# Two transformer layers: attention, token-shift feed-forward, attention, gated feed-forward

A Trainium2 kernel in raw Bass for eight cores, and a series of changes to it. Each change is traced through the code, then its result is given.

Each core carries two sequences of 2048 tokens by 1024 channels through three phases: `phase_a1`, `PhaseA2` and `PhaseB`. The PE does the matrix products into PSUM. ACT applies norms, exponentials and other functions, DVE does statistics and elementwise work, POOL adds residuals, and SP and POOL issue the DMAs, for weights and for small rings of SBUF tiles. `Rings.turn` normalizes a tile into `h`, transposes it through the PE and copies it into a channel-major buffer such as `h0`, `hx` or `h2`, while `tr3` transposes the already normalized `ht` into `h3` in the same way. Ordering is explicit: each engine and each DMA slot has a `Line` semaphore, an emitted instruction yields a token, and `wait` makes a queue wait for it. `after`, `tick` and `until` delay or pull forward parts of the emission so that the engines overlap.

## The inputs

The reference program's inputs, by name, type and shape, before any split over the cores:

~~~text
L0_attn_X: float32 [16, 2048, 1024]
L0_attn_Wq: float32 [1024, 1024]
L0_attn_bq: float32 [1024]
L0_attn_Wk: float32 [1024, 1024]
L0_attn_bk: float32 [1024]
L0_attn_Wv: float32 [1024, 1024]
L0_attn_bv: float32 [1024]
L0_ffn_W_r: float32 [1024, 1024]
L0_ffn_W_k: float32 [1024, 1024]
L0_ffn_W_v: float32 [1024, 1024]
L0_ffn_mu_r: float32 [1024]
L0_ffn_mu_k: float32 [1024]
L1_attn_Wq: float32 [1024, 1024]
L1_attn_Wk: float32 [1024, 1024]
L1_attn_Wv: float32 [1024, 1024]
L1_attn_Wpost: float32 [1024, 1024]
L1_ffn_w_gate: int32 [3072, 1024]
L1_ffn_w_up: int32 [3072, 1024]
L1_ffn_w_down: int32 [1024, 3072]
~~~

## The kernel

This version passes the check below. Parts that the changes do not touch are left out, as marked.

~~~python
import numpy as np
import concourse.bass as bass
import concourse.mybir as mybir
from concourse.bass_utils import run_bass_kernel_spmd
F32 = mybir.dt.float32
BF16 = mybir.dt.bfloat16
I32 = mybir.dt.int32
AF = mybir.ActivationFunctionType
ALU = mybir.AluOpType
AX = mybir.AxisListType
NSEQ = 2
S = 2048
D = 1024
DC = 8
NT = 16
NG = 4
TG = 512
HC = 24
EPS = 1e-5
SILU_EPS = EPS * (2.0 * 127.0 ** 3) ** 2
KB = 1024
U = 0.22
class Line:
    def __init__(self, nc, name, eng=None):
        self.name = name
        self.sem = nc.alloc_semaphore(name)
        self.n = 0
        self.e = eng
        self.seen = {}
    def wait(self, *toks):
        for t in toks:
            if t is None:
                continue
            src, val = t
            if val > self.seen.get(src.name, 0):
                self.e.wait_ge(src.sem, val)
                self.seen[src.name] = val
    def inc(self, ins):
        ins.then_inc(self.sem, 1)
        self.n += 1
        return (self, self.n)
    def dma(self, ins):
        ins.then_inc(self.sem, 16)
        self.n += 16
        return (self, self.n)
    def tok(self):
        return (self, self.n)
class Build:
# ... lines 49 to 61 left out
    def sb(self, name, cols, dt):
        size = cols * (4 if dt in (F32, I32) else 2)
        t = self.nc.alloc_sbuf_tensor_at(name, [128, cols], dt, offset=self.off)
        self.off += (size + 31) // 32 * 32
        assert self.off <= 229368, (name, self.off)
        return t
    def slot(self, name):
        if name not in self.slots:
            self.slots[name] = Line(self.nc, name)
        return self.slots[name]
    def engines(self):
        return (self.PE, self.ACT, self.DVE, self.POOL)
    def act(self, *a, **k):
        return self.ACT.inc(self.nc.scalar.activation(*a, **k))
    def after(self, us, fn):
        self.order += 1
        self.queue.append((self.now + us, self.order, fn))
        self.queue.sort(key=lambda q: q[:2])
    def tick(self, us):
        self.now += us
        if self.inside:
            return
        self.inside = True
        while self.queue and self.queue[0][0] <= self.now:
            self.queue.pop(0)[2]()
        self.inside = False
    def until(self, table, key):
        while key not in table:
            self.queue.pop(0)[2]()
        return table[key]
    def drain(self):
        while self.queue:
            self.queue.pop(0)[2]()
class Norm:
    RING = 8
    def __init__(self, B, name, eps):
        self.B, self.eps = B, eps
        self.t = B.sb(name, 18 * self.RING, F32)
        self.done = [None] * self.RING
        self.n = 0
    def stats(self, src, ready):
        B = self.B
        v = B.nc.vector
        j = self.n % self.RING
        self.n += 1
        c = lambda a, n=1: self.t[:, j * 18 + a: j * 18 + a + n]
        B.DVE.wait(*ready)
        B.DVE.wait(self.done[j])
        B.DVE.inc(v.bn_stats(c(0, 6), src[:, 0:512]))
        t = B.DVE.inc(v.bn_stats(c(6, 6), src[:, 512:1024]))
        B.DVE.wait(t)
        return j, c, B.DVE.inc(v.bn_aggr(c(12, 2), c(0, 12)))
    def root(self, c, var, t, by=None):
        B = self.B
# ... lines 116 to 128 left out
    def run(self, src, ready):
        j, c, t = self.stats(src, ready)
        sc, bi, t = self.root(c, c(13), t)
        return j, sc, bi, t
def consts(B):
# ... lines 134 to 145 left out
    P = B.POOL
# ... lines 147 to 161 left out
    B.t_const = P.inc(g.iota(B.cnt16[:], [[-128, NT]], base=2047, channel_multiplier=-1,
                             allow_small_or_imprecise_dtypes=True))
def transpose_tile(B, src, bank, dst, ready, bank_free, dst_free):
    nc = B.nc
    B.PE.wait(*ready)
    B.PE.wait(bank_free, B.t_const)
    for c in range(DC):
        ins = nc.tensor.transpose(bank[:, c * 128:(c + 1) * 128], src[:, c * 128:(c + 1) * 128], B.ident[:])
    t_pe = B.PE.inc(ins)
    B.DVE.wait(t_pe)
    B.DVE.wait(*dst_free)
    t = B.DVE.inc(nc.vector.tensor_copy(dst, bank.rearrange("p (c d) -> p c d", d=128)))
    B.tick(1.1)
    return t_pe, t
class Rings:
    def __init__(self, B):
        self.B = B
        self.xa = [B.sb(f"r_xa{i}", D, F32) for i in range(3)]
        self.xt = [B.sb(f"r_xt{i}", D, F32) for i in range(4)]
        self.o = [B.sb(f"r_o{i}", D, F32) for i in range(3)]
        self.h = [B.sb(f"r_h{i}", D, BF16) for i in range(2)]
        self.xa_list = []
        self.xt_list = []
        self.xa_tok, self.xt_tok = {}, {}
        self.xa_done, self.xt_done, self.o_done, self.h_done = {}, {}, {}, {}
        self.o_n = self.h_n = 0
        self.pt_free = None
    def load_xa(self, n):
        if n >= len(self.xa_list) or n in self.xa_tok:
            return
        B = self.B
        src, need = self.xa_list[n]
        if n >= 3:
            B.SP.wait(B.until(self.xa_done, n - 3))
        if need is not None:
            B.SP.wait(B.until(*need))
        self.xa_tok[n] = B.slot(f"dXa{n % 3}").dma(B.nc.sync.dma_start(out=self.xa[n % 3][:], in_=src))
    def load_xt(self, n):
        if n >= len(self.xt_list) or n in self.xt_tok:
            return
        B = self.B
        src, need = self.xt_list[n]
        if n >= 4:
            B.SP.wait(B.until(self.xt_done, n - 4))
        if need is not None:
            B.SP.wait(B.until(*need))
        self.xt_tok[n] = B.slot(f"dXt{n % 4}").dma(B.nc.sync.dma_start(out=self.xt[n % 4][:], in_=src))
    def take_o(self):
        n = self.o_n
        self.o_n += 1
        return n, self.o[n % 3], (self.B.until(self.o_done, n - 3) if n >= 3 else None)
    def turn(self, norm, src, ready, dst, dst_free, lag, then, used):
        B = self.B
        j, sc, bi, t = norm.run(src, ready)
        def apply():
            n = self.h_n
            self.h_n += 1
            h = self.h[n % 2]
            B.ACT.wait(t, B.until(self.h_done, n - 2) if n >= 2 else None)
            B.ACT.wait(*ready)
            ta = norm.done[j] = B.act(h[:], src[:], AF.Identity, scale=sc, bias=bi)
            used(ta, sc, bi, j, t)
            def flip():
                self.h_done[n], td = transpose_tile(B, h, B.p_t[:], dst, [ta], self.pt_free, dst_free())
                self.pt_free = td
                then(td)
            B.after(2.2, flip)
        B.after(lag, apply)
def phase_a1(B, W, SCR, R, A2):
    nc = B.nc
    PE, ACT, DVE, POOL, SP = B.PE, B.ACT, B.DVE, B.POOL, B.SP
    v, g, y = nc.vector, nc.gpsimd, nc.sync
    B.off = B.w0
    wv = B.sb("a_wv", DC * D, BF16)
    mm = B.sb("a_m", DC * D, BF16)
    o1 = B.off
    wqT = B.sb("a_wqT", DC * D, BF16)
    wkT = B.sb("a_wkT", DC * D, BF16)
    B.off = o1
    h0b = B.sb("a_h0b", DC * S, BF16)
    h0a = B.sb("a_h0a", DC * S, BF16)
    h0 = [h0a, h0b]
    B.off = B.e1
    gs = [B.sb(f"a_g{i}", DC * TG, BF16) for i in range(2)]
    es = [B.sb(f"a_e{i}", S, BF16) for i in range(2)]
    bvb = B.sb("a_bv", D, F32)
    bqk = B.sb("a_bqk", 16, F32)
    bqkb = B.sb("a_bqkb", 16, BF16)
    bpr = B.sb("a_bpr", 8, F32)
    bbs = B.sb("a_bbs", 2, F32)
    uw = B.sb("a_u", 8, F32)
    wb = B.sb("a_w", 8, BF16)
    cq = B.sb("a_cq", 16, F32)
    sm = B.sb("a_sm", 8 * 4, F32)
    pre = Norm(B, "a_pre", EPS)
    post = Norm(B, "a_post", EPS)
    assert B.off <= B.e2
    p_s = B.ps[:, 0:2048]
    p_v = B.ps[:, 2048:3072]
    p_g = B.p_n[:]
    tile = lambda T: W["x"][T // NT, (T % NT) * 128:(T % NT + 1) * 128, :]
    st_tok = B.x1_tok
    R.xa_list += [(tile(T), None) for T in range(32)] + A2.lists
    R.xt_list += [(tile(T), None) for T in range(32)] + A2.lists
    for T in range(3):
        R.load_xa(T)
    ls = B.slot("dBias")
    ls.dma(y.dma_start(out=bqk[:], in_=W["l0_bqk"]))
    t_b = ls.dma(y.dma_start(out=bvb[:], in_=W["l0_bvb"]))
    w_tok = {}
    for nm, dst in (("l0_wqT", wqT), ("l0_wkT", wkT), ("l0_wv", wv)):
        w_tok[nm] = B.slot("d" + nm).dma(g.dma_start(
            out=dst[:].rearrange("p (c d) -> p c d", d=D),
            in_=W[nm].rearrange("(c p) d -> p c d", p=128)))
    h_done = {}
    t_wfree = {}
    t_sc = {}
    g_ev = {}
    def prep(T):
        s, i = divmod(T, NT)
        R.load_xa(T)
        dst = h0[s][:].rearrange("p (c s) -> p c s", s=S)[:, :, i * 128:(i + 1) * 128]
        def used(ta, sc, bi, j, t):
            R.xa_done[T] = ta
            R.load_xa(T + 3)
        R.turn(pre, R.xa[T % 3], [R.xa_tok[T]], dst, lambda: [t_wfree[0]] if s else [], 3.6,
               lambda t: h_done.__setitem__(T, t), used)
    for T in range(8):
        prep(T)
        B.tick(5.0)
    B.drain()
    DVE.wait(t_b)
    DVE.inc(v.tensor_copy(bqkb[:], bqk[:]))
    t = DVE.inc(v.tensor_tensor(bpr[:], bqk[:, 0:8], bqk[:, 8:16], op=ALU.mult))
    DVE.wait(t)
    t_bb = DVE.inc(v.tensor_reduce(bbs[:, 1:2], bpr[:], axis=AX.X, op=ALU.add))
    ev = [None, None, None, None]
    PE.wait(w_tok["l0_wqT"], w_tok["l0_wkT"])
    n = 0
    for dc in range(DC):
        for half in range(2):
            b = n % 4
            PE.wait(ev[b])
            for jc in range(DC):
                ins = nc.tensor.matmul(
                    p_s[:, b * 512:(b + 1) * 512],
                    wqT[:, jc * D + dc * 128: jc * D + (dc + 1) * 128],
                    wkT[:, jc * D + half * 512: jc * D + (half + 1) * 512],
                    start=(jc == 0), stop=(jc == DC - 1))
            t = PE.inc(ins)
            dst = mm[:, dc * D + half * 512: dc * D + (half + 1) * 512]
            src = p_s[:, b * 512:(b + 1) * 512]
            if n % 2:
# ... lines 315 to 322 left out
    for e8 in range(8):
        for jc in range(DC):
            nc.tensor.matmul(p_g[:, e8:e8 + 1], wkT[:, jc * D + e8 * 128: jc * D + (e8 + 1) * 128],
                             bqkb[:, jc:jc + 1], start=(jc == 0), stop=(jc == DC - 1))
    for e8 in range(8):
        for jc in range(DC):
            ins = nc.tensor.matmul(p_g[:, 8 + e8:9 + e8], wqT[:, jc * D + e8 * 128: jc * D + (e8 + 1) * 128],
                                   bqkb[:, 8 + jc:9 + jc], start=(jc == 0), stop=(jc == DC - 1))
    t_wfree[0] = PE.inc(ins)
    PE.wait(B.t_const)
    t = PE.inc(nc.tensor.matmul(p_g[:, 16:17], B.onesf[:], bbs[:, 1:2], start=True, stop=True))
    DVE.wait(t)
    DVE.inc(v.tensor_copy(uw[:], p_g[:, 0:8]))
    DVE.inc(v.tensor_copy(wb[:], p_g[:, 8:16]))
    t_uw = DVE.inc(v.tensor_copy(bbs[:, 0:1], p_g[:, 16:17]))
    gb = [p_g, p_v[:, 0:512], p_v[:, 512:1024]]
    gb_free = [t_uw, None, None]
    s_free = None
    n_gb = 0
    cq_tok = {}
    def g_chunk(G, oc):
        nonlocal n_gb
        s, gi = divmod(G, NG)
        b = n_gb % 3 if G == 0 else 0
        n_gb += 1
        PE.wait(gb_free[b], *t_m)
        PE.wait(B.until(h_done, 4 * G + 3))
        for dc in range(DC):
            ins = nc.tensor.matmul(
                gb[b], mm[:, dc * D + oc * 128: dc * D + (oc + 1) * 128],
                h0[s][:, dc * S + gi * TG: dc * S + (gi + 1) * TG], start=(dc == 0), stop=(dc == DC - 1))
        t = PE.inc(ins)
        ACT.wait(t, t_uw)
        if G >= 2:
            ACT.wait(t_sc[4 * (G - 2) + 3])
        gb_free[b] = g_ev[(G, oc)] = B.act(gs[G % 2][:, oc * TG:(oc + 1) * TG], gb[b], AF.Identity,
                                           bias=uw[:, oc:oc + 1])
        B.g_done = t
        B.tick(8 * U)
    def w_col(G):
        s, gi = divmod(G, NG)
        PE.wait(gb_free[0], t_uw)
        for ti in range(4):
            i = 4 * gi + ti
            for dc in range(DC):
                ins = nc.tensor.matmul(p_g[:, ti:ti + 1], h0[s][:, dc * S + i * 128: dc * S + (i + 1) * 128],
                                       wb[:, dc:dc + 1], start=(dc == 0), stop=(dc == DC - 1))
        t = PE.inc(ins)
        DVE.wait(t, t_uw)
        if G >= 2:
            DVE.wait(B.until(ov_tok, 4 * (G - 2) + 3))
        for k, sign in ((0, -1.0), (8, 1.0)):
            gb_free[0] = cq_tok[G] = DVE.inc(v.tensor_scalar(
# ... lines 376 to 386 left out
    def tile_step(T):
# ... lines 388 to 413 left out
        if T >= 4:
            DVE.wait(B.until(ov_tok, T - 4))
        t = DVE.inc(v.tensor_tensor(p_s[:, ncols - 128: ncols], p_s[:, ncols - 128: ncols], B.cmask[:], op=ALU.add))
        DVE.wait(t)
# ... lines 418 to 421 left out
        def expo():
            nonlocal s_free
            ACT.wait(t_c4)
            s_free = ACT.inc(nc.scalar.activation(es[T % 2][:, 0:ncols], p_s[:, 0:ncols], AF.Exp, scale=1.0 / 32,
                                                  bias=c(2), accum_out=c(3)))
            res["em"] = B.act(c(4), c(2), AF.Exp, bias=nc0)
        def sums():
            DVE.wait(s_free, res["em"])
            t = DVE.inc(v.scalar_tensor_tensor(c(5), B.cnt16[:, i:i + 1], c(4), c(3), op0=ALU.mult, op1=ALU.add))
            DVE.wait(t)
            res["r"] = DVE.inc(v.reciprocal(c(7), c(5)))
# ... lines 433 to 437 left out
        else:
            A2.k_half(0, 2 * ti)
        PE.wait(w_tok["l0_wv"], *v_free)
        for dc in range(DC):
            for half in range(2):
# ... lines 443 to 448 left out
        ko, o, t_of = R.take_o()
        DVE.wait(t, t_b, t_of)
        t = DVE.inc(v.tensor_tensor(o[:], p_v[:], bvb[:], op=ALU.add))
        v_free = [t]
        j, cc, t_st = post.stats(o, [t])
        B.tick(16 * U)
        def root():
# ... lines 456 to 462 left out
            def apply():
                ACT.wait(t, t_st)
                ta = post.done[j] = B.act(o[:], o[:], AF.Identity, scale=sc, bias=bi)
                def add():
                    x = R.xt[T % 4]
                    POOL.wait(ta, R.xt_tok[T])
                    tp = R.o_done[ko] = POOL.inc(g.tensor_tensor(x[:], x[:], o[:], op=ALU.add))
                    SP.wait(tp)
                    R.xt_done[T] = st_tok[T] = B.slot(f"dX1s{T % 4}").dma(
                        y.dma_start(out=SCR["x1"][s, i * 128:(i + 1) * 128, :], in_=x[:]))
                B.after(1.5, add)
# ... lines 474 to 481 left out
    for T in range(32):
# ... lines 483 to 491 left out
        if T == 28:
            A2.xr_free = t_sc[27]
            A2.mix(0, "r", 0.0)
    A2.load("l1_wv", [B.v_done])
    A2.load("l1_wq", [t_sc[31], B.v_done])
    A2.load("l1_wk", [t_sc[31], B.v_done])
    return dict(s=s_free, v=v_free, g=gb_free[0], sc=t_sc[31])
class PhaseA2:
    def __init__(self, B, W, SCR, R):
        self.B, self.W, self.SCR, self.R = B, W, SCR, R
        B.off = B.w0
        self.wv = B.sb("b_wv", DC * D, BF16)
        self.fr = B.sb("b_fr", DC * D, BF16)
        self.wq = B.sb("b_wq", DC * D, BF16)
        self.wk = B.sb("b_wk", DC * D, BF16)
        self.fk = B.sb("b_fk", DC * D, BF16)
        self.fv = B.sb("b_fv", DC * D, BF16)
        B.off = B.e1
        self.xr = B.sb("b_xr", DC * TG, BF16)
        self.h2 = B.sb("b_h2", DC * TG, BF16)
        self.th = B.sb("b_th", D, F32)
        self.vs = [B.sb(f"b_vs{i}", D, BF16) for i in range(2)]
        self.post = Norm(B, "b_post", 4.0 * EPS)
        self.pre2 = Norm(B, "b_pre2", EPS)
        B.off = B.e2
        self.hx = B.sb("b_hx", DC * 520, BF16)
        self.xk = B.sb("b_xk", DC * TG, BF16)
        self.ka = B.sb("b_ka", DC * TG, BF16)
        self.dd = [B.sb(f"b_d{i}", TG, BF16) for i in range(2)]
        self.t2 = [B.sb(f"b_t{i}", D, BF16) for i in range(4)]
        self.mu = B.sb("b_mu", 16, F32)
        self.nq = B.sb("b_nq", 2 * 16, F32)
        self.nx = B.sb("b_nx", 32, F32)
        self.pre = Norm(B, "b_pre", EPS)
        self.hx3 = self.hx[:].rearrange("p (c s) -> p c s", s=520)
        self.dst = {"f0_wkT": self.fk, "f0_wrT": self.fr, "f0_wvT": self.fv,
                    "l1_wq": self.wq, "l1_wk": self.wk, "l1_wv": self.wv}
        self.w_tok = {}
        self.t2_free = [[] for _ in range(4)]
        self.t2_n = 0
        self.carry = None
        self.tr1 = {}
        self.tr2 = {}
        self.mixk, self.mixr = {}, {}
        self.k_pe, self.r_pe, self.kv_pe, self.v_pe = {}, {}, {}, {}
        self.ka_tok = {}
        self.xr_free = None
        self.pair_free = [[], [], []]
        self.n_pair = 0
        self.pn_free = None
        self.th_free = None
        self.vs_free = [None, None]
        self.x2_tok = {}
        self.kh_free = None
        self.qk_red = {}
        tile = lambda T: SCR["x1"][T // NT, (T % NT) * 128:(T % NT + 1) * 128, :]
        self.lists = [(tile(T), (B.x1_tok, T)) for T in range(32)]
        self.t_mu = B.slot("dMu").dma(B.nc.sync.dma_start(out=self.mu[:], in_=W["f0_mu"]))
    def load(self, nm, need):
        B = self.B
        B.POOL.wait(*need)
        self.w_tok[nm] = B.slot("d" + nm).dma(B.nc.gpsimd.dma_start(
            out=self.dst[nm][:].rearrange("p (c d) -> p c d", d=D),
            in_=self.W[nm].rearrange("(c p) d -> p c d", p=128)))
    def t2_take(self):
        k = self.t2_n % 4
        self.t2_n += 1
        return k
    def prep1(self, G, ti):
        B, R = self.B, self.R
        v = B.nc.vector
        T = 4 * G + ti
        n = 32 + T
        R.load_xa(n)
        dst = self.hx3[:, :, 8 + ti * 128: 8 + (ti + 1) * 128]
        def carry():
            if ti == 0:
                if G:
                    B.DVE.wait(B.until(self.mixr, G - 1), self.mixk[G - 1])
                if G % 4 == 0:
                    B.DVE.inc(v.memset(self.hx3[:, :, 7:8], 0.0))
                else:
                    B.DVE.inc(v.tensor_copy(self.hx3[:, :, 7:8], self.hx3[:, :, 519:520]))
                self.carry = B.DVE.tok()
            return [self.carry]
        def used(ta, sc, bi, j, t):
            R.xa_done[n] = ta
            R.load_xa(n + 3)
        R.turn(self.pre, R.xa[n % 3], [R.xa_tok[n]], dst, carry, 4.2, lambda t: self.tr1.__setitem__(T, t), used)
    def mix(self, G, which, gap):
        B = self.B
        v = B.nc.vector
        base, dst = (8, self.xk) if which == "k" else (0, self.xr)
        def piece(c):
            B.DVE.wait(self.t_mu, B.until(self.tr1, 4 * G + 3), self.carry)
            if which == "k":
                B.DVE.wait(self.k_pe.get((G - 1, 7)))
            else:
                B.DVE.wait(self.xr_free)
            h1 = self.hx[:, c * 520 + 8: c * 520 + 520]
            hp = self.hx[:, c * 520 + 7: c * 520 + 519]
            d = self.dd[c % 2]
            t = B.DVE.inc(v.tensor_tensor(d[:], h1, hp, op=ALU.subtract))
            B.DVE.wait(t)
            t = B.DVE.inc(v.scalar_tensor_tensor(dst[:, c * TG:(c + 1) * TG], d[:],
                                                 self.mu[:, base + c: base + c + 1], hp, op0=ALU.mult, op1=ALU.add))
            if c == DC - 1:
                (self.mixk if which == "k" else self.mixr)[G] = t
        for c in range(DC):
            if gap:
                B.after(c * gap, lambda c=c: piece(c))
            else:
                piece(c)
    def chunk(self, out, w, oc, act):
        nc = self.B.nc
        for dc in range(DC):
            ins = nc.tensor.matmul(out, w[:, dc * D + oc * 128: dc * D + (oc + 1) * 128],
                                   act[:, dc * TG:(dc + 1) * TG], start=(dc == 0), stop=(dc == DC - 1))
        return self.B.PE.inc(ins)
    def rows(self, out, w, half, act, ti):
        nc = self.B.nc
        for dc in range(DC):
            ins = nc.tensor.matmul(out, act[:, dc * TG + ti * 128: dc * TG + (ti + 1) * 128],
                                   w[:, dc * D + half * 512: dc * D + (half + 1) * 512],
                                   start=(dc == 0), stop=(dc == DC - 1))
        return self.B.PE.inc(ins)
    def k_half(self, G, oc):
        B = self.B
        B.PE.wait(self.kh_free, B.g_free(), B.until(self.mixk, G), self.w_tok["f0_wkT"])
        t = self.k_pe[(G, oc)] = self.chunk(B.p_n[:], self.fk, oc, self.xk)
        k = self.t2_take()
# ... lines 623 to 630 left out
    def pair(self):
        i = self.n_pair % 3
        self.n_pair += 1
        return i, self.B.ps[:, i * 1024:(i + 1) * 1024]
    def two(self, w_name, act, need, feature, idx):
        B = self.B
        i, bank = self.pair()
        B.PE.wait(*self.pair_free[i])
        B.PE.wait(*need)
        B.PE.wait(self.w_tok[w_name])
        w = self.dst[w_name]
        for h in range(2):
# ... lines 643 to 649 left out
    def keys(self, G, p):
        B = self.B
# ... lines 652 to 657 left out
        def square():
            B.DVE.wait(ta, self.kv_pe[4 * G - 1])
            t = B.DVE.inc(B.nc.vector.tensor_tensor(self.ka[:, 2 * p * TG:(2 * p + 2) * TG], self.t2[k][:],
                                                    self.t2[k][:], op=ALU.mult))
            self.t2_free[k] = [t]
            self.ka_tok[(G, 2 * p)] = self.ka_tok[(G, 2 * p + 1)] = t
        B.after(1.3, square)
        B.tick(8 * U)
    def f_tile(self, G, ti):
        B, R = self.B, self.R
        nc = B.nc
        T = 4 * G + ti
# ... lines 670 to 680 left out
        ko, o, t_of = R.take_o()
        B.DVE.wait(t, t_th, t_of)
        t = B.DVE.inc(nc.vector.scalar_tensor_tensor(o[:], self.th[:], 1.0, bank, op0=ALU.add, op1=ALU.mult))
        self.pair_free[i] = [t]
# ... lines 685 to 687 left out
        def apply():
            B.ACT.wait(t2, t)
            ta = self.post.done[j] = B.act(o[:], o[:], AF.Identity, scale=sc, bias=bi)
            def add():
                B.POOL.wait(ta, R.xt_tok[n])
                tp = R.o_done[ko] = B.POOL.inc(nc.gpsimd.tensor_tensor(x[:], x[:], o[:], op=ALU.add))
                B.after(2.6, lambda: self.prep2(T, n, tp))
            B.after(1.5, add)
        B.after(4.6, apply)
        B.tick(8 * U)
    def prep2(self, T, n, tp):
        B, R = self.B, self.R
# ... lines 700 to 702 left out
        dst = self.h2[:].rearrange("p (c s) -> p c s", s=TG)[:, :, ti * 128:(ti + 1) * 128]
        def used(ta, sc, bi, j, t):
            B.POOL.wait(t)
            B.POOL.inc(B.nc.gpsimd.tensor_copy(B.ab2[:, T * 2: T * 2 + 1], sc))
            t = B.POOL.inc(B.nc.gpsimd.tensor_copy(B.ab2[:, T * 2 + 1: T * 2 + 2], bi))
            self.pre2.done[j] = t
            B.SP.wait(tp, ta)
            R.xt_done[n] = self.x2_tok[T] = B.slot(f"dX2s{n % 4}").dma(
                B.nc.sync.dma_start(out=self.SCR["x2"][s, i * 128:(i + 1) * 128, :], in_=x[:]))
            R.load_xt(n + 4)
        R.turn(self.pre2, x, [tp], dst, lambda: [self.qk_pe] if G else [], 4.2,
               lambda t: self.tr2.__setitem__(T, t), used)
    def v_tile(self, G, ti):
        B = self.B
        T = 4 * G + ti
# ... lines 718 to 723 left out
        self.pair_free[i] = [ta]
        B.SP.wait(ta)
        self.vs_free[T % 2] = B.kvq_tok[(s, "v", i_)] = B.slot(f"dVs{T % 2}").dma(B.nc.sync.dma_start(
            out=self.SCR["v"][s].rearrange("c p (t e) -> p c t e", e=128)[:, :, i_, :],
            in_=vs[:].rearrange("p (c e) -> p c e", e=128)))
        B.tick(8 * U)
    def qk(self, G, is_q, p):
        B = self.B
# ... lines 732 to 747 left out
        self.pair_free[i] = [te]
        B.SP.wait(te)
        td = B.slot(f"dQs{k1}").dma(nc.sync.dma_start(out=out, in_=q[:].rearrange("p (c t) -> p c t", t=TG)))
        B.kvq_tok[(s, is_q, g, p)] = td
        sq_free = self.t2_free[k2]
        res = {}
        def square():
            if is_q:
                B.DVE.wait(te, *sq_free)
                res["t"] = B.DVE.inc(v.tensor_tensor(sq[:], q[:], q[:], op=ALU.mult))
            else:
                B.ACT.wait(te, *sq_free)
                res["t"] = B.act(sq[:], q[:], AF.Square)
            self.t2_free[k1] = [td, res["t"]]
# ... lines 762 to 779 left out
    def bound(self, s):
        B = self.B
        nc = B.nc
        v = nc.vector
        nx = self.nx
        B.DVE.wait(B.until(self.qk_red, (4 * s + 3, False, 3)))
        t = B.DVE.inc(v.tensor_reduce(nx[:, 0:4], self.nq[:, s * 16:(s + 1) * 16].rearrange("p (c g) -> p c g", g=4),
                                      axis=AX.X, op=ALU.max))
# ... lines 788 to 792 left out
        def spread():
            B.DVE.wait(t_p, B.t_const)
            for b in range(2):
                t = B.DVE.inc(v.tensor_scalar(nx[:, 16 + 4 * b: 20 + 4 * b], B.sel8[:, 4 * b: 4 * b + 4],
                                              nx[:, 6 + b: 7 + b], -1.0, op0=ALU.mult, op1=ALU.mult))
            def total():
                B.PE.wait(t, self.pn_free)
                tt = B.PE.inc(nc.tensor.matmul(B.p_n[:, 0:8], B.onesf[:], nx[:, 16:24], start=True, stop=True))
                B.DVE.wait(tt)
                self.pn_free = B.negm_tok[s] = B.DVE.inc(v.tensor_copy(B.negm[:, s * 8:(s + 1) * 8], B.p_n[:, 0:8]))
            B.after(1.0, total)
        B.after(2.0, spread)
    def run(self, left, PB):
        B, R = self.B, self.R
# ... lines 807 to 836 left out
class PhaseB:
    NK = 3
    NW = 3
    def __init__(self, B, W, SCR):
        self.B, self.W, self.SCR = B, W, SCR
        NK, NW = self.NK, self.NW
# ... lines 843 to 876 left out
    def load_job(self, J):
        if J >= 64:
            return
        B, SCR, NK = self.B, self.SCR, self.NK
        y = B.nc.sync
        G, pc = divmod(J, 8)
        s, g = divmod(G, NG)
        B.SP.wait(B.kvq_tok[(s, True, g, pc // 2)], B.kvq_tok[(s, "v", 15)], B.kvq_tok[(s, "v", 14)])
        for g4 in range(4):
            B.SP.wait(B.kvq_tok[(s, False, g4, pc // 2)])
        if J >= NK:
            B.SP.wait(self.job_pe[J - NK])
        sl = B.slot(f"dKVQ{J % NK}")
        sl.dma(y.dma_start(out=self.qb[J % NK][:], in_=SCR["q"][s, g, pc]))
        sl.dma(y.dma_start(out=self.kb[J % NK][:], in_=SCR["k"][s, pc]))
        self.kvq_ld[J] = sl.dma(y.dma_start(out=self.vb[J % NK][:], in_=SCR["v"][s, pc]))
    def prefetch(self, free):
        B = self.B
        self.early = free
        B.SP.wait(*free)
        for J in range(self.NK):
            self.load_job(J)
    def start(self):
        B, W = self.B, self.W
# ... lines 901 to 916 left out
    def att(self):
        B, NK = self.B, self.NK
        nc = B.nc
        v = nc.vector
        PE, ACT, DVE = B.PE, B.ACT, B.DVE
# ... lines 922 to 928 left out
        def scores(J, tc):
# ... lines 930 to 939 left out
            t = PE.inc(nc.tensor.matmul(bank[:, 512:1024], k_[64:128, tc * 128:(tc + 1) * 128], q_[64:128, :],
                                        start=True, stop=True, tile_position=(64, 0)))
            ACT.wait(t, pt_free[n % 4], B.until(B.negm_tok, s))
            te = B.act(self.pt[n % 4][:], bank, AF.Exp, bias=B.negm[:, s * 8 + pc: s * 8 + pc + 1])
            ps_free[b] = [te]
# ... lines 945 to 963 left out
        def finish(J, t_pe):
            G, pc = divmod(J, 8)
            self.job_pe[J] = t_pe
            DVE.wait(t_pe, B.until(self.a_tok, divmod(J - 1, 8)) if J else None)
            t_s = DVE.inc(v.tensor_copy(self.sums[:], p_l))
            t_cp = st["ev"] = DVE.inc(v.tensor_copy(self.pvs[:], p_o))
            self.load_job(J + NK)
            def piece(q4):
                DVE.wait(t_s)
                DVE.inc(v.reciprocal(self.sums[:, q4 * 128:(q4 + 1) * 128], self.sums[:, q4 * 128:(q4 + 1) * 128]))
            def last():
                DVE.wait(DVE.tok())
                if G >= 2:
                    DVE.wait(self.wpo_pe[G - 2])
                self.a_tok[(G, pc)] = DVE.inc(v.tensor_tensor(
                    self.aa[G % 2][:, pc * TG:(pc + 1) * TG], self.pvs[:], self.sums[:], op=ALU.mult))
# ... lines 980 to 994 left out
    def gelu(self, G):
        B = self.B
        for c in range(4):
            B.ACT.wait(B.until(self.a_tok, (G, 2 * c)), B.until(self.a_tok, (G, 2 * c + 1)))
            ap = self.aa[G % 2][:, c * 1024:(c + 1) * 1024]
            self.gel_tok[G] = B.act(ap, ap, AF.Gelu)
    def load_x2(self, G, ti):
        B = self.B
        T = 4 * G + ti
        s, i = divmod(T, NT)
        if T >= 3:
            B.SP.wait(B.until(self.xs_done, T - 3))
        self.x_tok[T] = B.slot(f"dX{T % 3}").dma(
            B.nc.sync.dma_start(out=self.xt[T % 3][:], in_=self.SCR["x2"][s, i * 128:(i + 1) * 128, :]))
    def load_w(self, G, hc):
        B, NW = self.B, self.NW
        n = G * HC + hc
        if n >= 8 * HC:
            return
        j = n % NW
        if n >= NW:
            B.SP.wait(self.gu_pe[n - NW])
        sl = B.slot(f"dWgu{j}")
        B.SP.wait(B.cast_tok)
        sl.dma(B.nc.sync.dma_start(out=self.wg[j][:], in_=self.SCR["wg"][hc % HC]))
        self.wgu_ld[n] = sl.dma(B.nc.sync.dma_start(out=self.wu[j][:], in_=self.SCR["wu"][hc % HC]))
    def ab_next(self):
        b = self.n_ab % 2
        self.n_ab += 1
        return b, self.B.ps[:, 2048 + b * 512: 2560 + b * 512]
    def take_o(self):
        n = self.o_n
        self.o_n += 1
        return n, self.ot[n % 2], (self.B.until(self.o_done, n - 2) if n >= 2 else None)
    def w_post(self, G, ti):
        B = self.B
        nc = B.nc
        T = 4 * G + ti
        s, i = divmod(T, NT)
        x = self.xt[T % 3]
        ko, o, t_of = self.take_o()
        B.ACT.wait(B.until(self.x_tok, T), t_of)
        t_h2 = B.act(o[:], x[:], AF.Identity, scale=B.ab2[:, 2 * T: 2 * T + 1], bias=B.ab2[:, 2 * T + 1: 2 * T + 2])
        for half in range(2):
            b, bank = self.ab_next()
            B.PE.wait(*self.ab_free[b])
            B.PE.wait(self.gel_tok[G], self.t_wp)
            for fc in range(DC):
# ... lines 1043 to 1051 left out
            if half == 1:
                j, sc, bi, t2 = self.pop.run(o, [t])
                def apply():
                    B.ACT.wait(t2, t)
                    ta = self.pop.done[j] = B.act(o[:], o[:], AF.Identity, scale=sc, bias=bi)
                    def add():
                        B.POOL.wait(ta, t_h2)
                        tp = self.o_done[ko] = B.POOL.inc(nc.gpsimd.tensor_tensor(x[:], x[:], o[:], op=ALU.add))
                        B.after(2.6, lambda: store(tp))
                    B.after(1.5, add)
                def store(tp):
                    B.SP.wait(tp)
                    self.x3_tok[T] = B.slot(f"dX3s{T % 3}").dma(
                        nc.sync.dma_start(out=self.SCR["x3"][s, i * 128:(i + 1) * 128, :], in_=x[:]))
                    j3, sc3, bi3, t3 = self.pre.run(x, [tp])
                    def apply3():
                        B.ACT.wait(t3, tp, self.h_pe.get(T - 4))
                        th = self.h3_tok[T] = self.pre.done[j3] = B.act(self.ht[ti][:], x[:], AF.Identity,
                                                                        scale=sc3, bias=bi3)
                        B.SP.wait(self.x3_tok[T])
                        self.xs_done[T] = th
                        if T + 3 < 32:
                            self.load_x2((T + 3) // 4, (T + 3) % 4)
                    B.after(3.8, apply3)
                B.after(3.8, apply)
            B.tick(8 * U)
            yield 8 * U
    def tr3(self, G):
        B = self.B
        for ti in range(4):
            T = 4 * G + ti
            b, bank = self.ab_next()
            dst = self.h3[:].rearrange("p (c s) -> p c s", s=TG)[:, :, ti * 128:(ti + 1) * 128]
            for t in self.ab_free[b]:
                B.PE.wait(t)
            self.h_pe[T], self.tr_tok[T] = transpose_tile(
                B, self.ht[ti], bank.bitcast(BF16), dst, [B.until(self.h3_tok, T)], None,
                [self.gu_pe[G * HC - 1]] if G else [])
            self.ab_free[b] = [self.tr_tok[T]]
            yield 1.1
    def gate_up(self, G):
        B = self.B
        nc = B.nc
        pA, pB = B.ps[:, 2048:2560], B.ps[:, 2560:3072]
        for hc in range(HC):
            n = G * HC + hc
            j = n % self.NW
            th = self.th[n % 2]
            B.PE.wait(self.wgu_ld[n], self.tr_tok[4 * G + 3], *self.ab_free[0])
            for dc in range(DC):
                ins = nc.tensor.matmul(pA, self.wg[j][:, dc * 128:(dc + 1) * 128], self.h3[:, dc * TG:(dc + 1) * TG],
                                       start=(dc == 0), stop=(dc == DC - 1))
            t = B.PE.inc(ins)
            B.ACT.wait(t, self.hh_tok.get(n - 2))
            t1 = B.act(th[:], pA, AF.Tanh, scale=1.0 / 254)
            B.DVE.wait(t1)
            t1 = B.DVE.inc(nc.vector.scalar_tensor_tensor(th[:], th[:], 1.0, pA, op0=ALU.add, op1=ALU.mult))
            self.ab_free[0] = [t1]
            B.tick(8 * U)
            yield 8 * U
            B.PE.wait(*self.ab_free[1])
            for dc in range(DC):
                ins = nc.tensor.matmul(pB, self.wu[j][:, dc * 128:(dc + 1) * 128], self.h3[:, dc * TG:(dc + 1) * TG],
                                       start=(dc == 0), stop=(dc == DC - 1))
            t = self.gu_pe[n] = B.PE.inc(ins)
            B.DVE.wait(t, t1)
            if G:
                B.DVE.wait(self.dn_pe[(G - 1, 3)])
            t = self.hh_tok[n] = B.DVE.inc(nc.vector.tensor_tensor(
                self.hh[:, hc * TG:(hc + 1) * TG], th[:], pB, op=ALU.mult))
            self.ab_free[1] = [t]
            self.load_w(G, hc + self.NW)
            B.tick(8 * U)
            yield 8 * U
    def load_x3(self, T):
        B = self.B
        s, i = divmod(T, NT)
        if T >= 2:
            B.SP.wait(B.until(self.z_done, T - 2))
        B.SP.wait(self.x3_tok[T])
        self.z_tok[T] = B.slot(f"dZ{T % 2}").dma(
            B.nc.sync.dma_start(out=self.xz[T % 2][:], in_=self.SCR["x3"][s, i * 128:(i + 1) * 128, :]))
    def down(self, G, ti):
        B = self.B
        nc = B.nc
        T = 4 * G + ti
# ... lines 1138 to 1141 left out
        for half in range(2):
            b, bank = self.ab_next()
            B.PE.wait(*self.ab_free[b])
            B.PE.wait(self.hh_tok[G * HC + HC - 1], self.t_wd)
            for hc in range(HC):
                wd, k = (self.wd[0], hc) if hc < 16 else (self.wd[1], hc - 16)
# ... lines 1148 to 1153 left out
            t = self.dn_pe[(G, ti)] = B.PE.inc(ins)
            B.ACT.wait(t, t_of)
            t = B.act(o[:, half * 512:(half + 1) * 512], bank, AF.Identity)
            self.ab_free[b] = [t]
            if half == 1:
                def stat():
                    j, sc, bi, t2 = self.pof.run(o, [t])
                    def apply():
                        B.ACT.wait(t2)
                        ta = self.pof.done[j] = B.act(o[:], o[:], AF.Identity, scale=sc, bias=bi)
                        def add():
                            B.POOL.wait(ta, self.z_tok[T])
                            tp = self.o_done[ko] = B.POOL.inc(nc.gpsimd.tensor_tensor(z[:], z[:], o[:], op=ALU.add))
                            B.SP.wait(tp)
                            self.z_done[T] = B.slot(f"dOut{T % 2}").dma(
                                nc.sync.dma_start(out=self.W["out"][s, i * 128:(i + 1) * 128, :], in_=z[:]))
                        B.after(1.6, add)
# ... lines 1171 to 1196 left out
    def run(self, A2):
        B = self.B
# ... lines 1199 to 1227 left out
        for t in (self.z_done[30], self.z_done[31]):
            B.SP.wait(t)
def build_program():
    nc = bass.Bass("TRN2", target_bir_lowering=False)
    W = {}
# ... lines 1233 to 1239 left out
    ]:
        W[nm] = nc.dram_tensor(nm, shp, dt, kind="ExternalInput").ap()
    W["out"] = nc.dram_tensor("out", [NSEQ, S, D], F32, kind="ExternalOutput").ap()
    SCR = {}
# ... lines 1244 to 1247 left out
    ]:
        SCR[nm] = nc.dram_tensor("s_" + nm, shp, dt, kind="Internal").ap()
    B = Build(nc)
# ... lines 1251 to 1253 left out
    def weight_casts(k):
        nm, hc = ("wg", "wu")[k % 2], k // 2 * 2
        B.cast_tok = B.slot("dCast").dma(nc.gpsimd.dma_start(out=SCR[nm][hc:hc + 2], in_=W["f1_" + nm][hc:hc + 2]))
# ... lines 1257 to 1261 left out
    R = Rings(B)
    B.e1 = B.off
    B.e2 = B.e1 + 30 * KB
    with nc.psum_tensor("ps", [128, 3 * 1024], F32) as ps, nc.psum_tensor("p_t", [128, D], BF16) as p_t, \
            nc.psum_tensor("p_n", [128, 512], F32) as p_n:
        B.ps, B.p_t, B.p_n = ps, p_t, p_n
        A2 = PhaseA2(B, W, SCR, R)
        PB = PhaseB(B, W, SCR)
# ... lines 1270 to 1295 left out
def kernel(**inputs):
    nc = build_program()
    in_maps = [in_map_for_core(inputs, c) for c in range(8)]
    res = run_bass_kernel_spmd(nc, in_maps, core_ids=list(range(8)))
    return np.concatenate([np.asarray(r["out"]) for r in res.results], axis=0)
~~~

## The check

Each version is built for the chip and then run in the instruction-level simulator with its race detector on. The run must end, and the outputs must be finite and agree with the reference within bounds. A version can fail by a data race (a PSUM bank conflict among them), a semaphore race, a deadlock, NaN or inf, wrong values, a read of memory that it has not written, or a refusal by the build. The simulator fills memory that was never written with NaN and refuses most reads of bytes that still belong to an earlier tile.

## Change 1, to the kernel above

~~~diff
--- before.py
+++ after.py
@@ -1080,15 +1080,11 @@
         B = self.B
         for ti in range(4):
             T = 4 * G + ti
-            b, bank = self.ab_next()
             dst = self.h3[:].rearrange("p (c s) -> p c s", s=TG)[:, :, ti * 128:(ti + 1) * 128]
-            for t in self.ab_free[b]:
-                B.PE.wait(t)
-            self.h_pe[T], self.tr_tok[T] = transpose_tile(
-                B, self.ht[ti], bank.bitcast(BF16), dst, [B.until(self.h3_tok, T)], None,
-                [self.gu_pe[G * HC - 1]] if G else [])
-            self.ab_free[b] = [self.tr_tok[T]]
-            yield 1.1
+            B.SP.wait(B.until(self.h3_tok, T), *([self.gu_pe[G * HC - 1]] if G else []))
+            self.h_pe[T] = self.tr_tok[T] = B.slot(f"dT3{ti}").dma(
+                B.nc.sync.dma_start_transpose(out=dst, in_=self.ht[ti][:]))
+            yield 0.0
     def gate_up(self, G):
         B = self.B
         nc = B.nc
@@ -1097,7 +1093,7 @@
             n = G * HC + hc
             j = n % self.NW
             th = self.th[n % 2]
-            B.PE.wait(self.wgu_ld[n], self.tr_tok[4 * G + 3], *self.ab_free[0])
+            B.PE.wait(self.wgu_ld[n], *[self.tr_tok[4 * G + ti] for ti in range(4)], *self.ab_free[0])
             for dc in range(DC):
                 ins = nc.tensor.matmul(pA, self.wg[j][:, dc * 128:(dc + 1) * 128], self.h3[:, dc * TG:(dc + 1) * TG],
                                        start=(dc == 0), stop=(dc == DC - 1))
~~~

In `tr3` the transpose of `ht` into `h3` moves from the PE, a PSUM bank and a DVE copy to DMA transposes on the SP queue, with one semaphore `dT3{ti}` per tile, and `gate_up` waits on four tokens. Two things are to be checked: whether the waits order every `h3` and `ht` access against these DMAs, and whether SP's in-order waits on `h3_tok` and `gu_pe` can always be met.

`tr3` makes SP wait for `h3_tok`, the ACT write of `self.ht[ti]`, and, from the second group on, for `self.gu_pe[G * HC - 1]`, the previous group's last up product. The Trainium skill's TensorE page has matmuls end in program order, so all earlier reads of `h3` are over. `apply3` rewrites `self.ht[ti]` behind `self.h_pe.get(T - 4)`, now the DMA's token, stored where `tr3` stored the old one. `gate_up` waits on all four tiles. `dT3{ti}` gains 16 per group, and its next DMA follows a `gu_pe` whose group waited for the previous value, so each value names one transpose. These accesses are ordered.

On SP, `B.until(self.h3_tok, T)` returns only once that activation is emitted, and `self.gu_pe[G * HC - 1]` is a plain lookup of a matmul already emitted. A token exists only after its instruction stands in a queue. Every wait therefore points backwards in one emission order, no circle can close, and SP's waits are met. The transposes also form a single SP stream.

Verdict: it passes the check.

Result: the version passed the check.

## Change 2, on top of change 1

~~~diff
--- before.py
+++ after.py
@@ -222,8 +222,8 @@
             ta = norm.done[j] = B.act(h[:], src[:], AF.Identity, scale=sc, bias=bi)
             used(ta, sc, bi, j, t)
             def flip():
-                self.h_done[n], td = transpose_tile(B, h, B.p_t[:], dst, [ta], self.pt_free, dst_free())
-                self.pt_free = td
+                B.SP.wait(ta, *dst_free())
+                td = self.h_done[n] = B.slot(f"dTr{n % 2}").dma(B.nc.sync.dma_start_transpose(out=dst, in_=h[:]))
                 then(td)
             B.after(2.2, flip)
         B.after(lag, apply)
@@ -514,7 +514,7 @@
         self.post = Norm(B, "b_post", 4.0 * EPS)
         self.pre2 = Norm(B, "b_pre2", EPS)
         B.off = B.e2
-        self.hx = B.sb("b_hx", DC * 520, BF16)
+        self.hx = B.sb("b_hx", DC * 528, BF16)
         self.xk = B.sb("b_xk", DC * TG, BF16)
         self.ka = B.sb("b_ka", DC * TG, BF16)
         self.dd = [B.sb(f"b_d{i}", TG, BF16) for i in range(2)]
@@ -523,7 +523,7 @@
         self.nq = B.sb("b_nq", 2 * 16, F32)
         self.nx = B.sb("b_nx", 32, F32)
         self.pre = Norm(B, "b_pre", EPS)
-        self.hx3 = self.hx[:].rearrange("p (c s) -> p c s", s=520)
+        self.hx3 = self.hx[:].rearrange("p (c s) -> p c s", s=528)
         self.dst = {"f0_wkT": self.fk, "f0_wrT": self.fr, "f0_wvT": self.fv,
                     "l1_wq": self.wq, "l1_wk": self.wk, "l1_wv": self.wv}
         self.w_tok = {}
@@ -563,15 +563,15 @@
         T = 4 * G + ti
         n = 32 + T
         R.load_xa(n)
-        dst = self.hx3[:, :, 8 + ti * 128: 8 + (ti + 1) * 128]
+        dst = self.hx3[:, :, 16 + ti * 128: 16 + (ti + 1) * 128]
         def carry():
             if ti == 0:
                 if G:
                     B.DVE.wait(B.until(self.mixr, G - 1), self.mixk[G - 1])
                 if G % 4 == 0:
-                    B.DVE.inc(v.memset(self.hx3[:, :, 7:8], 0.0))
+                    B.DVE.inc(v.memset(self.hx3[:, :, 15:16], 0.0))
                 else:
-                    B.DVE.inc(v.tensor_copy(self.hx3[:, :, 7:8], self.hx3[:, :, 519:520]))
+                    B.DVE.inc(v.tensor_copy(self.hx3[:, :, 15:16], self.hx3[:, :, 527:528]))
                 self.carry = B.DVE.tok()
             return [self.carry]
         def used(ta, sc, bi, j, t):
@@ -588,8 +588,8 @@
                 B.DVE.wait(self.k_pe.get((G - 1, 7)))
             else:
                 B.DVE.wait(self.xr_free)
-            h1 = self.hx[:, c * 520 + 8: c * 520 + 520]
-            hp = self.hx[:, c * 520 + 7: c * 520 + 519]
+            h1 = self.hx[:, c * 528 + 16: c * 528 + 528]
+            hp = self.hx[:, c * 528 + 15: c * 528 + 527]
             d = self.dd[c % 2]
             t = B.DVE.inc(v.tensor_tensor(d[:], h1, hp, op=ALU.subtract))
             B.DVE.wait(t)
@@ -1082,7 +1082,7 @@
             T = 4 * G + ti
             dst = self.h3[:].rearrange("p (c s) -> p c s", s=TG)[:, :, ti * 128:(ti + 1) * 128]
             B.SP.wait(B.until(self.h3_tok, T), *([self.gu_pe[G * HC - 1]] if G else []))
-            self.h_pe[T] = self.tr_tok[T] = B.slot(f"dT3{ti}").dma(
+            self.h_pe[T] = self.tr_tok[T] = B.slot(f"dTr{ti % 2}").dma(
                 B.nc.sync.dma_start_transpose(out=dst, in_=self.ht[ti][:]))
             yield 0.0
     def gate_up(self, G):
~~~

Transposes in `turn` become SP DMA transposes on `dTr0` and `dTr1`, which `tr3` now also uses, and the rows of `hx` are padded to 528 columns. Two things are to be checked: whether each `dTr` semaphore value waited on identifies one finished transpose, and whether the waits of `g_chunk` and `mix` on tile `4 * G + 3` cover all four tiles they read.

In `tr3`, tiles `4 * G` and `4 * G + 2` both use `dTr0`. If it stands at V, their tokens are V+16 and V+32. Between the two DMAs SP waits for `h3_tok` and `gu_pe[G * HC - 1]`, neither of which depends on the first DMA, so both can be in flight. `gate_up` makes the PE wait for V+16. The Trainium skill's DMA page says that engine completions of a later DMA can fill such a count, so V+16 does not identify the first transpose.

In `turn`, ACT waits for `h_done` of `n - 2`, so the token of tile `4 * G + 3` in `g_chunk` covers the transposes two and three turns back. The turn just before is not in that chain; ACT collects it in the turn after. The same chain holds for `mix`.

The failing wait is the PE's on `dTr0`: two DMAs can satisfy it. The matmuls also wait for V+32, all 32 increments, so there only the simulator's rule is broken.

Verdict: it fails with a semaphore race.

Result: the version failed with a semaphore race.

~~~text
SemaphoreRace: PE (I-16092) waits for semaphore $113 dTr0 >= 816, which can be met by SP (I-16087) (incremented it to 816) and also by SP (I-16089) (incremented it to 832): on hardware the wait may pass after either.
~~~

## Change 3, on top of change 1

~~~diff
--- before.py
+++ after.py
@@ -222,8 +222,8 @@
             ta = norm.done[j] = B.act(h[:], src[:], AF.Identity, scale=sc, bias=bi)
             used(ta, sc, bi, j, t)
             def flip():
-                self.h_done[n], td = transpose_tile(B, h, B.p_t[:], dst, [ta], self.pt_free, dst_free())
-                self.pt_free = td
+                B.SP.wait(ta, *dst_free())
+                td = self.h_done[n] = B.slot(f"dTr{n % 2}").dma(B.nc.sync.dma_start_transpose(out=dst, in_=h[:]))
                 then(td)
             B.after(2.2, flip)
         B.after(lag, apply)
@@ -346,7 +346,7 @@
         b = n_gb % 3 if G == 0 else 0
         n_gb += 1
         PE.wait(gb_free[b], *t_m)
-        PE.wait(B.until(h_done, 4 * G + 3))
+        PE.wait(*[B.until(h_done, 4 * G + ti) for ti in range(4)])
         for dc in range(DC):
             ins = nc.tensor.matmul(
                 gb[b], mm[:, dc * D + oc * 128: dc * D + (oc + 1) * 128],
@@ -514,7 +514,7 @@
         self.post = Norm(B, "b_post", 4.0 * EPS)
         self.pre2 = Norm(B, "b_pre2", EPS)
         B.off = B.e2
-        self.hx = B.sb("b_hx", DC * 520, BF16)
+        self.hx = B.sb("b_hx", DC * 528, BF16)
         self.xk = B.sb("b_xk", DC * TG, BF16)
         self.ka = B.sb("b_ka", DC * TG, BF16)
         self.dd = [B.sb(f"b_d{i}", TG, BF16) for i in range(2)]
@@ -523,7 +523,7 @@
         self.nq = B.sb("b_nq", 2 * 16, F32)
         self.nx = B.sb("b_nx", 32, F32)
         self.pre = Norm(B, "b_pre", EPS)
-        self.hx3 = self.hx[:].rearrange("p (c s) -> p c s", s=520)
+        self.hx3 = self.hx[:].rearrange("p (c s) -> p c s", s=528)
         self.dst = {"f0_wkT": self.fk, "f0_wrT": self.fr, "f0_wvT": self.fv,
                     "l1_wq": self.wq, "l1_wk": self.wk, "l1_wv": self.wv}
         self.w_tok = {}
@@ -563,15 +563,15 @@
         T = 4 * G + ti
         n = 32 + T
         R.load_xa(n)
-        dst = self.hx3[:, :, 8 + ti * 128: 8 + (ti + 1) * 128]
+        dst = self.hx3[:, :, 16 + ti * 128: 16 + (ti + 1) * 128]
         def carry():
             if ti == 0:
                 if G:
                     B.DVE.wait(B.until(self.mixr, G - 1), self.mixk[G - 1])
                 if G % 4 == 0:
-                    B.DVE.inc(v.memset(self.hx3[:, :, 7:8], 0.0))
+                    B.DVE.inc(v.memset(self.hx3[:, :, 15:16], 0.0))
                 else:
-                    B.DVE.inc(v.tensor_copy(self.hx3[:, :, 7:8], self.hx3[:, :, 519:520]))
+                    B.DVE.inc(v.tensor_copy(self.hx3[:, :, 15:16], self.hx3[:, :, 527:528]))
                 self.carry = B.DVE.tok()
             return [self.carry]
         def used(ta, sc, bi, j, t):
@@ -588,8 +588,8 @@
                 B.DVE.wait(self.k_pe.get((G - 1, 7)))
             else:
                 B.DVE.wait(self.xr_free)
-            h1 = self.hx[:, c * 520 + 8: c * 520 + 520]
-            hp = self.hx[:, c * 520 + 7: c * 520 + 519]
+            h1 = self.hx[:, c * 528 + 16: c * 528 + 528]
+            hp = self.hx[:, c * 528 + 15: c * 528 + 527]
             d = self.dd[c % 2]
             t = B.DVE.inc(v.tensor_tensor(d[:], h1, hp, op=ALU.subtract))
             B.DVE.wait(t)
@@ -1082,7 +1082,7 @@
             T = 4 * G + ti
             dst = self.h3[:].rearrange("p (c s) -> p c s", s=TG)[:, :, ti * 128:(ti + 1) * 128]
             B.SP.wait(B.until(self.h3_tok, T), *([self.gu_pe[G * HC - 1]] if G else []))
-            self.h_pe[T] = self.tr_tok[T] = B.slot(f"dT3{ti}").dma(
+            self.h_pe[T] = self.tr_tok[T] = B.slot(f"dTr{ti % 2}").dma(
                 B.nc.sync.dma_start_transpose(out=dst, in_=self.ht[ti][:]))
             yield 0.0
     def gate_up(self, G):
~~~

Transposes in `turn` become SP DMA transposes on `dTr0` and `dTr1`, shared with `tr3`; `hx` rows grow to 528 columns, and `g_chunk` waits on four tiles. Two things are to be checked: whether the wait of `mix` on `tr1` of tile `4 * G + 3` covers all four tiles it reads, and whether each `dTr` value waited on identifies one finished transpose.

Let tile `4 * G + 3` of `prep1` be turn n. ACT waits for `h_done` of `n - 2` before that activation, and SP waits for `ta` before the DMA, so turn n-2 has landed. SP's preceding transpose in `turn` brought in n-3 the same way, and so on back. By these waits the `tr1` token in `mix` covers every earlier turn, n-1 aside. If that turn is a `prep2` tile it writes `h2`; if it is tile `4 * G + 2`, these waits do not bring it in.

That chain also keeps one transpose in flight per `dTr` semaphore inside `turn`. `tr3` has no such chain. Its tiles `4 * G` and `4 * G + 2` both raise `dTr0`, from V to V+16 and V+32, and SP's waits between them, `h3_tok` and `gu_pe`, depend on neither DMA. The PE's wait for V+16 in `gate_up` can be met by either one, which is a semaphore race. Its matmuls also wait for V+32, so at this wait only the simulator's rule is broken.

Verdict: it fails with a semaphore race.

Result: the version failed with a semaphore race.

~~~text
SemaphoreRace: PE (I-16116) waits for semaphore $113 dTr0 >= 816, which can be met by SP (I-16111) (incremented it to 816) and also by SP (I-16113) (incremented it to 832): on hardware the wait may pass after either.
~~~
